# A change to a kernel

A Trainium2 kernel in Tile. Each change is traced through the code before it is run; then its result is given, and at the end why.

## The inputs

From the reference program:

~~~python
kernel_name = 'mk_adj_preln_d2_adj_64_eb52b3'
_drawn_inputs = setup_inputs
def setup_inputs(seed: int = 0):
    np.random.seed(seed)
    _w = jnp.asarray
    def _rec_inputs():
        import jax
        import jax.numpy as jnp
        _gk = jax.random.key(seed)
        x = -0.006082 + 1.001 * jax.random.normal(jax.random.fold_in(_gk, 1), (128, 128, 64), jnp.float32)
        _a = jax.random.bernoulli(jax.random.fold_in(_gk, 2), 0.0625, (128, 128, 128))
        _a = jnp.logical_or(_a, jnp.swapaxes(_a, -1, -2))
        _a = jnp.logical_or(_a, jnp.eye(128, dtype=bool))
        _af = _a.astype(jnp.float32)
        _af = _af * jax.random.uniform(jax.random.fold_in(_gk, 3), (128, 128, 128), jnp.float32, 0.05, 4.42607)
        adj = _af
        return x, adj
    x, adj = _rec_inputs()
    def _L0_gnn_setup():
        import jax, jax.numpy as jnp
        import numpy as np
        key = jax.random.key(seed)
        ks = jax.random.split(key, 6)
        B, N, F, H, O = (2, 512, 64, 192, 64)
        x = jax.random.normal(ks[0], (B, N, F), dtype=jnp.float32)
        adj = jax.random.normal(ks[1], (B, N, N), dtype=jnp.float32)
        W1 = jax.random.normal(ks[2], (2 * F, H), dtype=jnp.float32) * (1.0 / np.sqrt(2 * F))
        b1 = jax.random.normal(ks[3], (H,), dtype=jnp.float32) * 0.02
        W2 = jax.random.normal(ks[4], (H, O), dtype=jnp.float32) * (1.0 / np.sqrt(H))
        b2 = jax.random.normal(ks[5], (O,), dtype=jnp.float32) * 0.02
        return {'x': x, 'adj': adj, 'W1': W1, 'b1': b1, 'W2': W2, 'b2': b2}
    _L0_gnn_all = _L0_gnn_setup()
    _L0_gnn_in = {k: v for k, v in _L0_gnn_all.items() if k in ('W1', 'b1', 'W2', 'b2', )}
    del _L0_gnn_all
    def _L1_gnn_setup():
        import jax, jax.numpy as jnp
        import numpy as np
        B, N, F_IN, F_OUT = (32, 2048, 64, 64)
        key = jax.random.key(seed)
        k1, k2, k3 = jax.random.split(key, 3)
        vertices = jax.random.normal(k1, (B, N, F_IN), dtype=jnp.float32)
        g_mat = jax.random.uniform(k2, (B, N, N), dtype=jnp.float32)
        W = jax.random.normal(k3, (F_OUT, F_IN), dtype=jnp.float32) * (1.0 / np.sqrt(F_IN))
        return {'vertices': vertices, 'g_mat': g_mat, 'W': W}
    _L1_gnn_all = _L1_gnn_setup()
    _L1_gnn_in = {k: v for k, v in _L1_gnn_all.items() if k in ('W', )}
    del _L1_gnn_all
    return {
        "x": x,
        "adj": adj,
        "L0_gnn_W1": _L0_gnn_in["W1"],
        "L0_gnn_b1": _L0_gnn_in["b1"],
        "L0_gnn_W2": _L0_gnn_in["W2"],
        "L0_gnn_b2": _L0_gnn_in["b2"],
        "L1_gnn_W": _L1_gnn_in["W"],
    }
def setup_inputs(seed=0):
    import zlib
    import numpy as np
    out = dict(_drawn_inputs(seed))
    spreads = {}
    factors = {}
    for name, (base, spread) in spreads.items():
        noise = np.random.default_rng([zlib.crc32(name.encode()), seed]).standard_normal(out[name].shape)
        drawn = base * np.exp(spread * noise) if base else spread * noise
        out[name] = jnp.asarray(drawn.astype(out[name].dtype))
    for name, factor in factors.items():
        out[name] = (out[name] * factor).astype(out[name].dtype)
    return out
~~~

## The kernel

This version passes the check below. Parts that the changes do not touch are left out, as marked.

~~~python
from contextlib import ExitStack
import concourse.bass as bass
import concourse.tile as tile
from concourse import mybir
from concourse.masks import make_identity, make_upper_triangular
from concourse._compat import with_exitstack
F32 = mybir.dt.float32
F16 = mybir.dt.float16
BF16 = mybir.dt.bfloat16
I32 = mybir.dt.int32
AF = mybir.ActivationFunctionType
ALU = mybir.AluOpType
AX = mybir.AxisListType
PSUM = bass.MemoryType.PSUM
DRAM = bass.MemoryType.DRAM
P = 128
F = 64
H = 192
O = 64
# ... lines 20 to 30 stand in the diff
OV0 = 1024.0
@with_exitstack
def tile_kernel(ctx: ExitStack, tc: tile.TileContext, x, adj, W1, b1, W2, b2, W, out):
# ... lines 34 to 41 stand in the diff
    pz = pctx.enter_context(tc.tile_pool(name="pz", bufs=3, space=PSUM))
    px = pctx.enter_context(tc.tile_pool(name="px", bufs=2, space=PSUM))
    def ct(shape, dt, name):
        return const.tile(shape, dt, tag=name, name=name)
    prep_ctx = ExitStack()
# ... lines 47 to 49 left out
    def misc(shape, dt, name):
        return px.tile(shape, dt, tag="px", name=name)
    ident = ct([P, P], F32, "ident")
    make_identity(nc, ident)
    ident16 = ct([P, P], F16, "ident16")
    nc.vector.tensor_copy(ident16, ident)
    tri = ct([P, P], F16, "tri")
    make_upper_triangular(nc, tri, 1.0, diag=True)
    nc.vector.memset(tri[0:64, 64:128], 0.0)
    nc.vector.scalar_tensor_tensor(tri, ident, POS0, tri, ALU.mult, ALU.add)
    half = ct([P, 2], F16, "half")
# ... lines 61 to 63 left out
    iop = ct([P, 1], F32, "iop")
    nc.gpsimd.iota(iop, [[0, 1]], base=0, channel_multiplier=1, allow_small_or_imprecise_dtypes=True)
    ec = ct([P, 32], F16, "ec")
    nc.gpsimd.iota(ec, [[1, 32]], base=int(OV0 + POS0) + CAP + 1, channel_multiplier=0, allow_small_or_imprecise_dtypes=True)
    eps = ct([P, 1], F32, "eps")
    nc.gpsimd.memset(eps, EPS)
    w1 = pt_([P, H], F32, "w1")
    wa = pt_([P, H], F32, "wa")
    wb = pt_([P, H], F32, "wb")
    b1b = pt_([P, H], F32, "b1b")
# ... lines 74 to 113 left out
    nc.vector.tensor_scalar(w2b, w2b, sic[:, 1:2], None, ALU.mult)
    pw = misc([P, P], F32, "pw")
    nc.tensor.transpose(pw, wl, ident)
    nc.vector.tensor_copy(wlt, pw)
    def split2(hi, lo, src):
        nc.vector.tensor_copy(hi, src)
        nc.vector.tensor_tensor(lo, src, hi, ALU.subtract)
    wA = ct([P, 2, H], F16, "wA")
    wC = ct([P, 2, H], F16, "wC")
    nc.vector.tensor_tensor(wa, wa, wb, ALU.add)
    nc.vector.tensor_tensor(wa, wa, sc, ALU.mult)
    split2(wA[:, 0, :], wA[:, 1, :], wa)
    nc.vector.scalar_tensor_tensor(wb, wb, -1.0, sc, ALU.mult, ALU.mult)
    split2(wC[:, 0, :], wC[:, 1, :], wb)
    nc.vector.tensor_tensor(b1b, b1b, sc, ALU.mult)
    bh = pt_([P, 2, H], F16, "bh")
    split2(bh[:, 0, :], bh[:, 1, :], b1b)
    bpat = pt_([P, H], F16, "bpat")
    nc.vector.tensor_scalar(bpat, bh[:, 0, :], ident[:, 2 * RB : 2 * RB + 1], None, ALU.mult)
    nc.vector.scalar_tensor_tensor(
        bpat, bh[:, 1, :], ident[:, 2 * RB + 1 : 2 * RB + 2], bpat, ALU.mult, ALU.add
# ... lines 135 to 138 left out
    nc.vector.tensor_tensor(b2r, b2b, b2h[:, 0, :], ALU.subtract)
    nc.vector.tensor_copy(b2h[:, 1, :], b2r)
    nc.vector.tensor_tensor(b2r, b2r, b2h[:, 1, :], ALU.subtract)
    nc.vector.tensor_copy(b2h[:, 2, :], b2r)
    b2p = ct([P, O], BF16, "b2p")
    nc.vector.tensor_scalar(b2p, b2h[:, 0, :], ident[:, 0:1], None, ALU.mult)
    for i in (1, 2):
        nc.vector.scalar_tensor_tensor(
# ... lines 147 to 166 stand in the diff
        AS.append(t)
    pat = pt_([P, P], F16, "pat")
    ones2 = pt_([P, 1], F32, "ones2")
    nc.vector.tensor_tensor(
        ones2, ident[:, 2 * RB : 2 * RB + 1], ident[:, 2 * RB + 1 : 2 * RB + 2], ALU.add
    )
    for c0, n in BLK:
        nc.vector.tensor_tensor(pat[:, c0 : c0 + n], ident[:, 0:n], ident[:, RB : RB + n], ALU.add)
    nc.vector.tensor_scalar(pat, pat, ones2, None, ALU.add)
    seg_at, seg_e = [], []
    at = e = 0
    for c, w in SEGS:
        seg_at.append(at)
        seg_e.append(e)
        at += c * w
        e += c
# ... lines 183 to 205 stand in the diff
        nc.vector.tensor_scalar(room[:, 0:w], room[:, 0:w], float(c), None, ALU.add)
    prep_ctx.close()
    flagD = tc.dram_tile([1, B], F32, name="flagD")
# ... lines 209 to 215 stand in the diff
        g = t * G + i * HG
        nc.sync.dma_start(d["adj", i], adj[g : g + HG].rearrange("b j k -> j b k"))
    def s0_adjt(t, i):
        d = groups[t]
        a = sp.tile([P, HG, P], F32, tag="adjT", name=f"adjT{t}_{i}", bufs=2)
        pt = misc([P, HG, P], F32, f"pt{t}_{i}")
        for q in range(HG):
            nc.tensor.transpose(pt[:, q, :], d["adj", i][:, q, :], ident)
        nc.scalar.activation(a, pt, AF.Copy)
        if i == 0:
            d["adjD"] = dr.tile([P, G, P], F32, tag="adjD", name=f"adjD{t}", bufs=10)
            d["WD"] = dr.tile([P, G, P], F16, tag="WD", name=f"WD{t}", bufs=10)
        nc.sync.dma_start(d["adjD"][:, i * HG : (i + 1) * HG, :], a)
        d["maskT", i] = sp.tile([P, HG, P], F16, tag="maskT", name=f"maskT{t}_{i}", bufs=2)
        nc.vector.tensor_scalar(d["maskT", i], a, 0.0, None, ALU.is_gt)
    def s0_w(t, i):
        d = groups[t]
        w = sp.tile([P, HG, P], F16, tag="Ws", name=f"Ws{t}_{i}", bufs=2)
        pt = misc([P, HG, P], F32, f"pW{t}_{i}")
        for q in range(HG):
            nc.tensor.matmul(pt[:, q, :], d["maskT", i][:, q, :], tri, start=True, stop=True)
# ... lines 237 to 244 stand in the diff
        for q in range(HG):
# ... lines 246 to 252 stand in the diff
        nc.vector.tensor_scalar(T, X, float(CAP), float(CAP), ALU.max, ALU.subtract)
        nc.vector.tensor_scalar(C, X, float(CAP), None, ALU.min)
        b["f"] = sp.tile([P, sb], F16, tag="f", name=f"f{n}", bufs=2)
        nc.vector.tensor_scalar(b["f"], T[:, :, 0], OV0, None, ALU.add)
        o = sp.tile([P, sb], F32, tag="o", name=f"o{n}", bufs=1)
        nc.vector.tensor_tensor(o, T[:, :, 0], T[:, :, 1], ALU.add)
        k1 = sp.tile([P, sb], F32, tag="k1", name=f"k1{n}", bufs=1)
        nc.vector.scalar_tensor_tensor(k1, C[:, :, 0], 16.0, C[:, :, 1], ALU.mult, ALU.add)
        nc.vector.scalar_tensor_tensor(k1, o, 256.0, k1, ALU.mult, ALU.add)
        key = sp.tile([P, sb], F32, tag="key", name=f"key{n}", bufs=1)
        nc.vector.tensor_scalar(key, k1, 128.0, iop, ALU.mult, ALU.add)
        pk = misc([sb, P], F32, f"pk{n}")
        nc.tensor.transpose(pk, key, ident)
        b["ks"] = sp.tile([sb, P], F32, tag="ks", name=f"ks{n}", bufs=1)
        nc.vector.tensor_copy(b["ks"], pk)
        b["st"] = sp.tile([sb, P], F32, tag="st", name=f"st{n}", bufs=1)
    def s0_sort(n, i):
        b = batches[n]
        s = b["st"][:, 8 * i : 8 * i + 8]
        nc.vector.max(out=s, in_=b["ks"])
        if i < P // 8 - 1:
            nc.vector.match_replace(
# ... lines 275 to 310 stand in the diff
            b["jD"][i * G : (i + 1) * G, :]
            .rearrange("g r -> (g r)")
            .unsqueeze(0)
            .to_broadcast([P, G * P]),
        )
        d["W"] = sp.tile([P, G, P], F16, tag="W", name=f"W{t}", bufs=2)
# ... lines 317 to 329 stand in the diff
        nc.scalar.activation(d["permT"][:, i * HG : (i + 1) * HG, :], pt, AF.Copy)
    def norm(src, name):
        shape = [P, G, F]
        sm = sp.tile([P, G], F32, tag="sm", name=f"sm{name}")
        nc.vector.tensor_reduce(sm, src, AX.X, ALU.add)
        mean = sp.tile([P, G], F32, tag="mean", name=f"mean{name}")
        nc.vector.tensor_scalar(mean, sm, 1.0 / F, None, ALU.mult)
# ... lines 337 to 343 stand in the diff
        nc.scalar.activation(sd, vs, AF.Sqrt, bias=eps, scale=1.0 / F)
        rs = sp.tile([P, G], F32, tag="rs", name=f"rs{name}")
        nc.vector.reciprocal(rs, sd)
        xn = sp.tile(shape, F32, tag="xn", name=f"xn{name}", bufs=1)
        nc.gpsimd.tensor_tensor(xn, xc, rs.unsqueeze(2).to_broadcast(shape), ALU.mult)
# ... lines 349 to 355 stand in the diff
        xn = norm(d["x"], f"a{t}")
        d["hp"] = sp.tile([P, G, 2, F], F16, tag="hp", name=f"hp{t}", bufs=1)
        nc.scalar.activation(d["hp"][:, :, 0, :], xn, AF.Relu)
# ... lines 359 to 426 stand in the diff
        nc.vector.tensor_scalar(ov[:, :, 64:128], d["W"][:, :, 64:128], thr, None, ALU.is_ge)
        nc.vector.tensor_tensor(
            ov[:, :, 64:128],
            ov[:, :, 64:128],
            b["f"][:, i * G : (i + 1) * G].unsqueeze(2).to_broadcast([P, G, 64]),
            ALU.mult,
        )
        d["WT"] = sp.tile([P, G, P], F16, tag="WT", name=f"WT{t}", bufs=2)
# ... lines 435 to 455 stand in the diff
        o = sp.tile([P, 4, HG, P], F16, tag="OH", name=f"OH{t}_{hf}_{b}", bufs=6)
# ... lines 457 to 463 stand in the diff
        o = sp.tile([P, HG, NT], F16, tag="OH", name=f"OH{t}_{hf}_4", bufs=6)
        d["OH", hf, 4] = o
        v = OV0 + POS0 + CAP + 1
        for (c, w), a, e in zip(SEGS, seg_at, seg_e):
            if c * w * HG > 200 or c == 1:
# ... lines 469 to 475 stand in the diff
                    )
# ... lines 477 to 506 stand in the diff
                for (c, w), at in zip(SEGS, seg_at):
                    k = min(w, r0 + n) - r0
                    if k <= 0:
                        continue
                    if k == w and c * w == k * c and r0 == 0:
                        if run is None:
                            run = [at, at + c * w]
                        else:
                            run[1] = at + c * w
                    else:
                        todo.append((at, c, w, k))
                for at, c, w, k in todo:
# ... lines 519 to 529 stand in the diff
        n = max(len(o) for o in ops_list)
        for i in range(n):
            for ops in ops_list:
                if i < len(ops):
                    o, l, r, st = ops[i]
                    nc.tensor.matmul(o, l, r, start=st, stop=i == len(ops) - 1)
    def bank(unit, b):
        t, hf, u = unit["id"]
        z = pz.tile([P, 2, 512], F32, tag="z", name=f"z{t}_{hf}_{u}_{b}")
        if u < 2:
            for i in range(2):
                emit([gather(t, hf, b, z[:, i, :], slice(0, P), 2 * u + i, 0, P)])
        else:
            for i in range(2):
                emit(
                    [
                        gather(t, hf, b, z[:, i, :], slice(0, 64), 2 * i, P, 64),
# ... lines 547 to 554 stand in the diff
            acc = unit[b - 2].rearrange("p g d r -> p (g d r)")
            nc.vector.scalar_tensor_tensor(
                acc, z.rearrange("p g c -> p (g c)"), 0.0, acc, ALU.max, ALU.add
            )
        else:
            acc = unit[0]
            for (c, w), at in zip(SEGS, seg_at):
                zz = z[:, :, at : at + c * w]
                if c == 1:
                    ac = acc[:, :, 0, 0:w]
                    nc.vector.scalar_tensor_tensor(ac, zz, 0.0, ac, ALU.max, ALU.add)
                else:
                    ac = acc[:, :, 0 :: 4 // c, 0:w]
                    nc.vector.scalar_tensor_tensor(
                        ac, zz.rearrange("p g (c w) -> p g c w", c=c), 0.0, ac, ALU.max, ALU.add
                    )
    def fold(unit):
# ... lines 572 to 580 stand in the diff
            g = hf * HG + 2 * u
            dst = d["F0"][:, g : g + 2, :]
        else:
# ... lines 584 to 591 stand in the diff
            b["gD"][i * G : (i + 1) * G, :]
            .rearrange("g r -> (g r)")
# ... lines 594 to 601 stand in the diff
        d = groups[t]
        py = misc([P, G // 2, P], F32, f"py{t}")
        f0 = d["F0"].rearrange("p (q i) r -> p q i r", i=2)
        dd = d["D"].rearrange("p (q i) r -> p q i r", i=2)
        for i in range(2):
            s = slice(i * 64, (i + 1) * 64)
            nc.tensor.matmul(py[s], b2p[0:3, :], dd[:, :, i, :], start=True, stop=False)
            nc.tensor.matmul(py[s], w2a, f0[:, :, i, :], start=False, stop=False)
        nc.tensor.matmul(py, w2b, d["F1"], start=False, stop=True)
        d["yT"] = sp.tile([P, G // 2, P], F32, tag="yT", name=f"yT{t}", bufs=1)
        nc.scalar.activation(d["yT"], py, AF.Copy)
    def s4_yr(t):
        d = groups[t]
        py = misc([P, G // 2, P], F32, f"pyr{t}")
# ... lines 616 to 622 stand in the diff
        nc.scalar.activation(y[:, 1, :], r, AF.Copy)
        nc.gpsimd.tensor_tensor(y[:, 2, :], r, y[:, 1, :], ALU.subtract)
        d["y3"] = y
    def s4_x1(t):
        d = groups[t]
        pu = misc([P, G, F], F32, f"pu{t}")
        for g in range(G):
            for p in range(3):
                nc.tensor.matmul(
                    pu[:, g, :],
                    d["permT"][:, g, :],
                    d["y3"][:, p, g * 64 : (g + 1) * 64],
# ... lines 635 to 647 stand in the diff
        for g in range(G):
            s = slice((g % 2) * F, (g % 2 + 1) * F)
# ... lines 650 to 663 stand in the diff
            d["x1"].rearrange("p g f -> p (g f)"),
            ALU.add,
        )
        nc.sync.dma_start(out[t * G : (t + 1) * G].rearrange("b n o -> n b o"), ot)
    def S0A(t):
        L = []
        for i in range(2):
            L.append(lambda i=i: s0_load(t, i))
            L.append(lambda i=i: s0_adjt(t, i))
            L.append(lambda i=i: s0_w(t, i))
            L.append(lambda i=i: s0_x(t, i))
        return L
    def S0B(n):
        L = [lambda: s0_key(n)]
# ... lines 678 to 700 stand in the diff
        L.append(lambda: s2_tail(t, hf))
# ... lines 702 to 746 stand in the diff
                for i, f in enumerate(l):
                    merged.append(((i + 0.5) / n, f))
            merged.sort(key=lambda a: a[0])
            merged = [f for _, f in merged]
            steps = []
            for u in range(3):
                unit = {"id": (t, hf, u)}
                steps.append((bank, unit, 0))
                if prev is not None:
                    steps.append((bank, prev, 4))
                    steps.append((fold, prev))
                for b in range(1, 4):
                    steps.append((bank, unit, b))
                prev = unit
            done = 0
            for i, s in enumerate(steps):
# ... lines 763 to 769 left out
    for f in S4(NGR - 1):
# ... lines 771 to 778 left out
    flf = ft([1, B], "flf")
# ... lines 780 to 784 left out
    def dense_norm(src, h):
# ... lines 786 to 788 left out
        xc = ft([P, F], "xc")
        nc.vector.tensor_scalar(xc, src, sm, None, ALU.subtract)
        sq = ft([P, F], "sq")
# ... lines 792 to 799 left out
    def dense(g):
        xt = ft([P, F], "xt")
        nc.sync.dma_start(xt, x[bass.ds(g, 1)].rearrange("a n f -> n (a f)"))
        at = ft([P, P], "at")
# ... lines 804 to 821 left out
        hT = ft([F, P], "hT")
# ... lines 823 to 850 left out
        py = pf.tile([P, P], F32, tag="pa", name="fb_py")
# ... lines 852 to 854 left out
        x1 = ft([P, F], "x1")
        nc.vector.tensor_tensor(x1, py[:, 0:O], xt, ALU.add)
        h2 = ft([P, F], "h2")
        dense_norm(x1, h2)
        pg = pf.tile([P, P], F32, tag="pa", name="fb_pg")
        nc.tensor.matmul(pg[0:F, :], h2, atT, start=True, stop=True)
        ag = ft([F, P], "ag")
        nc.vector.tensor_copy(ag, pg[0:F, :])
        po = pf.tile([P, P], F32, tag="pa", name="fb_po")
        nc.tensor.matmul(po[:, 0:O], ag, wlt[0:F, 0:F], start=True, stop=True)
        ot = ft([P, F], "ot")
        nc.vector.tensor_tensor(ot, po[:, 0:O], x1, ALU.add)
        nc.sync.dma_start(out[bass.ds(g, 1)].rearrange("a n f -> n (a f)"), ot)
    any_over = nc.values_load(tot[0:1, 0:1], min_val=0, max_val=P)
    with tc.If(any_over > 0):
        with tc.For_i(0, B, 1) as g:
# ... lines 871 to 875 left out
def kernel(**inputs):
    import numpy as _np
    import concourse.bacc as _bacc
    import concourse.tile as _tile
# ... lines 880 to 882 left out
    arrays, args = {}, []
    for name in _INS:
        a = _np.ascontiguousarray(inputs[name])
        arrays[f"in_{name}_dram"] = a
        args.append(nc.dram_tensor(f"in_{name}_dram", a.shape, _mybir.dt.from_np(a.dtype), kind="ExternalInput").ap())
    for i, (shape, dtype) in enumerate(_OUTS):
        dt = _mybir.dt.from_np(_np.dtype(dtype))
        args.append(nc.dram_tensor(f"out_{i}_dram", shape, dt, kind="ExternalOutput").ap())
    with _tile.TileContext(nc) as tc:
        tile_kernel(tc, *args)
    r = _run(nc, [arrays], core_ids=[0])
    got = tuple(r.results[0][f"out_{i}_dram"] for i in range(len(_OUTS)))
    return got[0]
~~~

## The check

Each version is built for the chip and then run in the instruction-level simulator with its race detector on. The run must end, and the outputs must be finite and agree with the reference within bounds. A version can fail by a data race, a semaphore race, a deadlock, NaN or inf, wrong values, a read of memory that it has not written, or a refusal by the build. The simulator fills memory that was never written with NaN and refuses most reads of bytes that still belong to an earlier tile. Tile gives a tile its slot at its first write; tiles of one tag take their slots in the order in which the code first writes them, while other ready work may be reordered; a deadlock over slots is found when the kernel is built. The race detector takes semaphore waits and drains, with what follows from them, as order. Queue order serves between TensorE's matmuls and transposes, except in the row-tile case below; on another engine it does not order a compute instruction's write after an earlier compute instruction's read, whatever the distance. It also counts as data races, when nothing orders them, two engines on one PSUM bank and 32-partition quadrant, reads included; two matmuls from different row tiles of one tiling mode into one bank and quadrant; and two Pool instructions in which different Q7 cores both read or both write the same 16 partitions, the cores being counted from each operand's start partition. A wait on an engine's compute instruction covers its earlier compute instructions. Most reads of SBUF or PSUM bytes last written under another tensor's name are refused, padding included.

## Change 1, to the kernel above

~~~diff
--- before.py
+++ after.py
@@ -20,11 +20,12 @@
 EPS = 1e-5
 G = 8
 HG = 4
-SB = 32
+FIRST = 32
+ACT3 = (2,)
 CAP = 8
 RB = 47
 BLK = ((0, 47), (47, 47), (94, 34))
-SEGS = ((1, 108), (1, 94), (2, 74), (2, 40), (2, 20), (4, 8), (4, 2))
+SEGS = ((2, 106), (2, 72), (2, 38), (2, 20), (4, 8), (4, 2))
 NT = 512
 NEG = -32768.0
 POS0 = 256.0
@@ -34,8 +35,12 @@
     nc = tc.nc
     B = x.shape[0]
     NGR = B // G
-    sb = min(SB, B)
-    GPB = sb // G
+    NH = 2 * NGR
+    sizes = [min(FIRST, B)]
+    if B > FIRST:
+        sizes.append(B - FIRST)
+    first = [sum(sizes[:n]) // G for n in range(len(sizes))]
+    batch_of = [n for n, z in enumerate(sizes) for _ in range(z // G)]
     const = ctx.enter_context(tc.tile_pool(name="const", bufs=1))
     dr = ctx.enter_context(tc.tile_pool(name="dr", bufs=2, space=DRAM))
     pctx = ctx.enter_context(ExitStack())
@@ -147,20 +152,20 @@
             b2p, b2h[:, i, :], ident[:, i : i + 1], b2p, ALU.mult, ALU.add
         )
     AS = []
-    for i in range(2):
-        t = ct([P, G, 3, H], F16, f"AS{i}")
-        nc.gpsimd.memset(t, 0.0)
+    for i in range(3):
+        t = ct([P, HG, 3, H], F16, f"AS{i}")
+        nc.gpsimd.memset(t[0:64], 0.0)
         nc.scalar.activation(
             t[64:96],
-            bpat[64:96, :].unsqueeze(1).unsqueeze(1).to_broadcast([32, G, 3, H]),
+            bpat[64:96, :].unsqueeze(1).unsqueeze(1).to_broadcast([32, HG, 3, H]),
             AF.Copy,
         )
         nc.scalar.activation(
             t[96:128],
-            ident[96:128, 96 + i * G : 96 + (i + 1) * G]
+            ident[96:128, 96 + i * HG : 96 + (i + 1) * HG]
             .unsqueeze(2)
             .unsqueeze(2)
-            .to_broadcast([32, G, 3, H]),
+            .to_broadcast([32, HG, 3, H]),
             AF.Copy,
             scale=NEG,
         )
@@ -183,23 +188,21 @@
     NE = e
     assert at <= NT
     NTU = at
+    NM = 2 * CAP * P
     MA = []
     for i in range(2):
-        t = ct([P, 2, CAP, P], F16, f"MAm{i}")
+        t = ct([P, NM + NT], F16, f"MA{i}")
         nc.vector.tensor_copy(
-            t.rearrange("p a b r -> p (a b) r"), pat.unsqueeze(1).to_broadcast([P, 2 * CAP, P])
+            t[:, 0:NM].rearrange("p (a r) -> p a r", r=P),
+            pat.unsqueeze(1).to_broadcast([P, 2 * CAP, P]),
         )
-        u = ct([P, NT], F16, f"MAt{i}")
-        nc.vector.memset(u, 0.0)
+        u = t[:, NM:]
         for (c, w), a in zip(SEGS, seg_at):
             nc.vector.tensor_copy(
                 u[:, a : a + c * w].rearrange("p (c w) -> p c w", c=c),
                 pat[:, 0:w].unsqueeze(1).to_broadcast([P, c, w]),
             )
-        MA.append((t, u))
-    CSR = [ct([P, 3, P], F16, f"cs{i}") for i in range(2)]
-    for t in CSR:
-        nc.vector.memset(t, 0.0)
+        MA.append((t[:, 0:NM].rearrange("p (a e r) -> p a e r", a=2, e=CAP), u, t))
     room = ct([P, P], F16, "room")
     nc.vector.memset(room, 0.0)
     for c, w in SEGS:
@@ -209,7 +212,7 @@
     work = ctx.enter_context(ExitStack())
     sp = work.enter_context(tc.tile_pool(name="sp", bufs=2))
     groups = [dict() for _ in range(NGR)]
-    batches = [dict() for _ in range(NGR // GPB)]
+    batches = [dict() for _ in sizes]
     def s0_load(t, i):
         d = groups[t]
         d["adj", i] = sp.tile([P, HG, P], F32, tag="adj", name=f"adj{t}_{i}", bufs=2)
@@ -237,8 +240,9 @@
         nc.scalar.activation(w, pt, AF.Copy)
         nc.sync.dma_start(d["WD"][:, i * HG : (i + 1) * HG, :], w)
     def s0_x(t, i):
-        d, b = groups[t], batches[t // GPB]
-        k = t % GPB
+        n = batch_of[t]
+        d, b, sb = groups[t], batches[n], sizes[n]
+        k = t - first[n]
         if k == 0 and i == 0:
             b["X"] = sp.tile([P, sb, 2], F32, tag="X", name=f"X{t}", bufs=2)
         pt = misc([P, HG, 2], F32, f"pX{t}_{i}")
@@ -246,7 +250,7 @@
             nc.tensor.matmul(pt[:, q, :], d["maskT", i][:, q, :], half, start=True, stop=True)
         nc.vector.tensor_copy(b["X"][:, k * G + i * HG : k * G + (i + 1) * HG, :], pt)
     def s0_key(n):
-        b = batches[n]
+        b, sb = batches[n], sizes[n]
         X = b["X"]
         T = sp.tile([P, sb, 2], F32, tag="T", name=f"T{n}", bufs=1)
         C = sp.tile([P, sb, 2], F32, tag="C", name=f"C{n}", bufs=1)
@@ -275,36 +279,63 @@
                 out=b["ks"], in_to_replace=s, in_values=b["ks"], imm_value=-1.0
             )
     def s0_dec(n):
-        b = batches[n]
+        b, sb = batches[n], sizes[n]
         ki = sp.tile([sb, P], I32, tag="ki", name=f"ki{n}", bufs=1)
         nc.vector.tensor_copy(ki, b["st"])
-        di = sp.tile([sb, 4, P], I32, tag="di", name=f"di{n}", bufs=1)
+        di = sp.tile([sb, 4, P], I32, tag="jb", name=f"di{n}", bufs=1)
         nc.vector.tensor_scalar(di[:, 0, :], ki, 127, None, ALU.bitwise_and)
-        nc.vector.tensor_scalar(
-            di[:, 1, :], ki, 7, 15, ALU.logical_shift_right, ALU.bitwise_and
-        )
-        nc.vector.tensor_scalar(
-            di[:, 2, :], ki, 11, 15, ALU.logical_shift_right, ALU.bitwise_and
-        )
+        for i, sh in ((1, 11), (2, 7)):
+            nc.vector.tensor_scalar(
+                di[:, i, :], ki, sh, 15, ALU.logical_shift_right, ALU.bitwise_and
+            )
         nc.vector.tensor_scalar(di[:, 3, :], ki, 15, None, ALU.logical_shift_right)
-        df = sp.tile([sb, 4, P], F16, tag="df", name=f"df{n}", bufs=2)
+        df = sp.tile([sb, 4, P], F16, tag="df", name=f"df{n}", bufs=1)
         nc.vector.tensor_copy(df, di)
         b["df"] = df
+        b["jD"] = dr.tile([sb, P], F16, tag="jD", name=f"jD{n}", bufs=2)
+        nc.sync.dma_start(b["jD"], df[:, 0, :])
+    def s0_ind(n, i):
+        b, sb = batches[n], sizes[n]
+        df = b["df"]
+        if i == 0:
+            b["ind"] = sp.tile([sb, NM + NT], F16, tag="ind", name=f"ind{n}", bufs=1)
+            if NTU < NT:
+                nc.vector.memset(b["ind"][:, NM + NTU :], 0.0)
+        m = b["ind"][:, 0:NM].rearrange("p (a e r) -> p a e r", a=2, e=CAP)
+        u = b["ind"][:, NM:]
+        if i < CAP // 2:
+            for e in (2 * i, 2 * i + 1):
+                nc.vector.tensor_scalar(m[:, :, e, :], df[:, 1:3, :], float(e), None, ALU.is_le)
+        else:
+            i -= CAP // 2
+            (c, w), a, e = SEGS[i], seg_at[i], seg_e[i]
+            for k in range(c):
+                nc.vector.tensor_scalar(
+                    u[:, a + k * w : a + (k + 1) * w],
+                    df[:, 3, 0:w],
+                    float(e + k),
+                    None,
+                    ALU.is_le,
+                )
+    def s0_end(n):
+        b, sb = batches[n], sizes[n]
+        df = b["df"]
+        b["iD"] = dr.tile([sb, NM + NT], F16, tag="iD", name=f"iD{n}", bufs=2)
+        nc.sync.dma_start(b["iD"], b["ind"])
+        dg = sp.tile([sb, P], BF16, tag="dg", name=f"dg{n}", bufs=1)
+        nc.vector.tensor_tensor(dg, df[:, 1, :], df[:, 2, :], ALU.add)
+        nc.vector.tensor_tensor(dg, dg, df[:, 3, :], ALU.add)
+        b["gD"] = dr.tile([sb, P], BF16, tag="gD", name=f"gD{n}", bufs=2)
+        nc.sync.dma_start(b["gD"], dg)
         over = sp.tile([sb, P], F16, tag="over", name=f"over{n}", bufs=1)
         nc.vector.tensor_tensor(over, df[:, 3, :], room[0:sb, :], ALU.subtract)
         fl = sp.tile([sb, 1], F32, tag="fl", name=f"fl{n}", bufs=1)
         nc.vector.tensor_reduce(fl, over, AX.X, ALU.max)
-        nc.sync.dma_start(flagD[:, n * sb : (n + 1) * sb].rearrange("o g -> g o"), fl)
-        dg = sp.tile([sb, P], BF16, tag="dg", name=f"dg{n}", bufs=1)
-        nc.vector.tensor_tensor(dg, df[:, 1, :], df[:, 2, :], ALU.add)
-        nc.vector.tensor_tensor(dg, dg, df[:, 3, :], ALU.add)
-        b["jD"] = dr.tile([sb, P], F16, tag="jD", name=f"jD{n}", bufs=2)
-        b["gD"] = dr.tile([sb, P], BF16, tag="gD", name=f"gD{n}", bufs=2)
-        nc.sync.dma_start(b["jD"], df[:, 0, :])
-        nc.sync.dma_start(b["gD"], dg)
+        g0 = first[n] * G
+        nc.sync.dma_start(flagD[:, g0 : g0 + sb].rearrange("o g -> g o"), fl)
     def s1_perm(t):
-        d, b = groups[t], batches[t // GPB]
-        i = t % GPB
+        d, b = groups[t], batches[batch_of[t]]
+        i = t - first[batch_of[t]]
         jb = sp.tile([P, G, P], F16, tag="jb", name=f"jb{t}", bufs=1)
         nc.sync.dma_start(
             jb.rearrange("p g r -> p (g r)"),
@@ -317,13 +348,10 @@
         nc.sync.dma_start(d["W"], d["WD"])
         d["perm"] = sp.tile([P, G, P], F16, tag="perm", name=f"perm{t}", bufs=2)
         nc.vector.tensor_scalar(d["perm"], jb, iop, None, ALU.is_equal)
-        d["cs"] = CSR[t % 2]
-        r0 = 96 + (t % 2) * G
-        nc.sync.dma_start(d["cs"][r0 : r0 + G, :, :], b["df"][i * G : (i + 1) * G, 1:4, :])
     def s1_permt(t, i):
         d = groups[t]
         if i == 0:
-            d["permT"] = sp.tile([P, G, P], BF16, tag="permT", name=f"permT{t}", bufs=3)
+            d["permT"] = sp.tile([P, G, P], BF16, tag="permT", name=f"permT{t}", bufs=2)
         pt = misc([P, HG, P], F16, f"pp{t}_{i}")
         for q in range(HG):
             nc.tensor.transpose(pt[:, q, :], d["perm"][:, i * HG + q, :], ident16)
@@ -337,7 +365,7 @@
         xc = sp.tile(shape, F32, tag="xc", name=f"xc{name}", bufs=1)
         nc.gpsimd.tensor_tensor(xc, src, mean.unsqueeze(2).to_broadcast(shape), ALU.subtract)
         sq = sp.tile(shape, F32, tag="sq", name=f"sq{name}", bufs=1)
-        nc.gpsimd.tensor_tensor(sq, xc, xc, ALU.mult)
+        nc.scalar.activation(sq, xc, AF.Square)
         vs = sp.tile([P, G], F32, tag="vs", name=f"vs{name}")
         nc.vector.tensor_reduce(vs, sq, AX.X, ALU.add)
         sd = sp.tile([P, G], F32, tag="sd", name=f"sd{name}")
@@ -349,7 +377,7 @@
         return xn
     def s1_load(t):
         d = groups[t]
-        d["x"] = sp.tile([P, G, F], F32, tag="x", name=f"x{t}", bufs=2)
+        d["x"] = sp.tile([P, G, F], F32, tag="x", name=f"x{t}", bufs=1)
         nc.sync.dma_start(d["x"], x[t * G : (t + 1) * G].rearrange("b n f -> n b f"))
     def s1_norm(t):
         d = groups[t]
@@ -359,68 +387,53 @@
         nc.vector.scalar_tensor_tensor(
             d["hp"][:, :, 1, :], xn, 0.0, d["hp"][:, :, 0, :], ALU.max, ALU.subtract
         )
-    def s1_ht(t, q):
+    def s1_ht(t, hf, q):
         d = groups[t]
         if q == 0:
-            d["hT"] = sp.tile([P, G, 2, P], F16, tag="hT", name=f"hT{t}", bufs=1)
-        pt = misc([P, 2, 2, P], F32, f"ph{t}_{q}")
+            d["hT", hf] = sp.tile([P, HG, 2, P], F16, tag="hT", name=f"hT{t}_{hf}", bufs=2)
+        pt = misc([P, 2, 2, P], F32, f"ph{t}_{hf}_{q}")
         for i in range(2):
-            g = 2 * q + i
+            g = hf * HG + 2 * q + i
             l = d["hp"][:, g, :, :].rearrange("p a f -> p (a f)")
             nc.tensor.matmul(pt[:, i, 0, :], l, ident16, start=True, stop=True)
             nc.tensor.matmul(pt[:, i, 1, :], l, d["perm"][:, g, :], start=True, stop=True)
-        nc.scalar.activation(d["hT"][:, 2 * q : 2 * q + 2, :, :], pt, AF.Copy)
-    def s1_ac(t, g):
-        d = groups[t]
-        if g == 0:
-            d["pC"] = sp.tile([P, G, 2, H], F16, tag="pC", name=f"pC{t}", bufs=2)
-        if g % HG == 0:
-            d["pA"] = sp.tile([P, HG, 2, H], F16, tag="pA", name=f"pA{t}_{g}", bufs=2)
-        pp = misc([P, 2, H], F32, f"pac{t}_{g}")
+        nc.scalar.activation(d["hT", hf][:, 2 * q : 2 * q + 2, :, :], pt, AF.Copy)
+    def s1_ac(t, hf, q):
+        d = groups[t]
+        if q == 0:
+            d["pt", hf] = sp.tile([P, HG, 2, 2, H], F16, tag="pt", name=f"pt{t}_{hf}", bufs=3)
+        o = d["pt", hf][:, q]
+        pp = misc([P, 2, H], F32, f"pac{t}_{hf}_{q}")
         for i, w in ((0, wC), (1, wA)):
             for p in range(2):
                 nc.tensor.matmul(
-                    pp[:, 1 - i, :], d["hT"][:, g, i, :], w[:, p, :], start=p == 0, stop=p == 1
+                    pp[:, i, :], d["hT", hf][:, q, i, :], w[:, p, :], start=p == 0, stop=p == 1
                 )
-        for j, q in ((0, d["pA"][:, g % HG]), (1, d["pC"][:, g])):
-            nc.scalar.activation(q[:, 0, :], pp[:, j, :], AF.Copy)
-            nc.vector.tensor_tensor(q[:, 1, :], pp[:, j, :], q[:, 0, :], ALU.subtract)
-    def s1_stack(t, i):
-        d = groups[t]
-        s = slice(i * HG, (i + 1) * HG)
-        if i == 0:
-            d["CS"] = sp.tile([P, G, 2, H], F16, tag="CS", name=f"CS{t}", bufs=2)
+        nc.scalar.activation(o[:, 0], pp, AF.Copy)
+        nc.vector.tensor_tensor(o[:, 1], pp, o[:, 0], ALU.subtract)
+    def s1_stack(t, hf):
+        d, b = groups[t], batches[batch_of[t]]
+        hh = 2 * t + hf
+        src = d["pt", hf]
+        cs = d["CS", hf] = sp.tile([P, HG, 2, H], F16, tag="CS", name=f"CS{t}_{hf}", bufs=3)
         for p in range(2):
             for kb in range(2):
                 nc.sync.dma_start(
-                    d["CS"][p * 64 : (p + 1) * 64, s, kb, :],
-                    d["pC"][kb * 64 : (kb + 1) * 64, s, p, :],
+                    cs[p * 64 : (p + 1) * 64, :, kb, :], src[kb * 64 : (kb + 1) * 64, :, p, 0, :]
                 )
-            for b, (r0, n) in enumerate(BLK):
+            for i, (r0, n) in enumerate(BLK):
                 nc.sync.dma_start(
-                    AS[t % 2][p * RB : p * RB + n, s, b, :], d["pA"][r0 : r0 + n, :, p, :]
+                    AS[hh % 3][p * RB : p * RB + n, :, i, :], src[r0 : r0 + n, :, p, 1, :]
                 )
-    def s1_invalid(t):
-        d = groups[t]
-        m, u = MA[t % 2]
-        s = slice(96, 128)
-        for kb in range(2):
-            for e in range(CAP):
-                nc.vector.tensor_scalar(
-                    m[s, kb, e, :], d["cs"][s, 1 - kb, :], float(e), None, ALU.is_le
-                )
-        for (c, w), a, e in zip(SEGS, seg_at, seg_e):
-            for i in range(c):
-                nc.vector.tensor_scalar(
-                    u[s, a + i * w : a + (i + 1) * w],
-                    d["cs"][s, 2, 0:w],
-                    float(e + i),
-                    None,
-                    ALU.is_le,
-                )
+    def s1_silence(t, hf):
+        b = batches[batch_of[t]]
+        hh = 2 * t + hf
+        g0 = (t - first[batch_of[t]]) * G + hf * HG
+        r0 = 96 + (hh % 3) * HG
+        nc.sync.dma_start(MA[hh % 2][2][r0 : r0 + HG, :], b["iD"][g0 : g0 + HG, :])
     def s2_wt(t):
-        d, b = groups[t], batches[t // GPB]
-        i = t % GPB
+        d, b = groups[t], batches[batch_of[t]]
+        i = t - first[batch_of[t]]
         ov = sp.tile([P, G, P], F16, tag="ov", name=f"ov{t}", bufs=1)
         thr = POS0 + CAP + 1
         nc.vector.tensor_scalar(ov[:, :, 0:64], d["W"][:, :, 0:64], thr, OV0, ALU.is_ge, ALU.mult)
@@ -435,21 +448,22 @@
         nc.vector.tensor_tensor(d["WT"], ov, d["W"], ALU.add)
     def s2_pos(t, hf, q):
         d = groups[t]
-        g = hf * HG + q
         if q == 0:
-            d["pm", hf] = sp.tile([P, HG, 3, P], F16, tag="pm", name=f"pm{t}_{hf}", bufs=1)
-        pt = misc([P, 3, P], F32, f"pm{t}_{g}")
-        for kb in range(2):
-            for p in range(2):
-                nc.tensor.matmul(
-                    pt[p * 64 : (p + 1) * 64, kb, :],
-                    d["W"][:, g, kb * 64 : (kb + 1) * 64],
-                    d["perm"][:, g, :],
-                    start=True,
-                    stop=True,
-                )
-        nc.tensor.matmul(pt[:, 2, :], d["WT"][:, g, :], d["perm"][:, g, :], start=True, stop=True)
-        nc.scalar.activation(d["pm", hf][:, q, :, :], pt, AF.Copy)
+            d["pn", hf] = sp.tile([P, HG, 2, P], F16, tag="pn", name=f"pn{t}_{hf}", bufs=1)
+        pt = misc([P, 2, 2, P], F32, f"pm{t}_{hf}_{q}")
+        for i in range(2):
+            g = hf * HG + 2 * q + i
+            nc.tensor.matmul(pt[:, i, 0, :], d["W"][:, g, :], d["perm"][:, g, :], start=True, stop=True)
+            nc.tensor.matmul(pt[:, i, 1, :], d["WT"][:, g, :], d["perm"][:, g, :], start=True, stop=True)
+        nc.scalar.activation(d["pn", hf][:, 2 * q : 2 * q + 2, :, :], pt, AF.Copy)
+        if q == 1:
+            d["pm", hf] = sp.tile([P, 2, HG, P], F16, tag="pm", name=f"pm{t}_{hf}", bufs=2)
+            for kb in range(2):
+                for p in range(2):
+                    nc.sync.dma_start(
+                        d["pm", hf][p * 64 : (p + 1) * 64, kb, :, :],
+                        d["pn", hf][kb * 64 : (kb + 1) * 64, :, 0, :],
+                    )
     def s2_main(t, hf, b):
         d = groups[t]
         kb, dh = b // 2, b % 2
@@ -457,7 +471,7 @@
         d["OH", hf, b] = o
         for i in range(4):
             nc.vector.tensor_scalar(
-                o[:, i], d["pm", hf][:, :, kb, :], POS0 + 4 * dh + i + 1, None, ALU.is_equal
+                o[:, i], d["pm", hf][:, kb, :, :], POS0 + 4 * dh + i + 1, None, ALU.is_equal
             )
     def s2_tail(t, hf):
         d = groups[t]
@@ -469,7 +483,7 @@
                 for i in range(c):
                     nc.vector.tensor_scalar(
                         o[:, :, a + i * w : a + (i + 1) * w],
-                        d["pm", hf][:, :, 2, 0:w],
+                        d["pn", hf][:, :, 1, 0:w],
                         v + e + i,
                         None,
                         ALU.is_equal,
@@ -477,30 +491,29 @@
             else:
                 nc.vector.tensor_tensor(
                     o[:, :, a : a + c * w].rearrange("p g (c w) -> p g c w", c=c),
-                    d["pm", hf][:, :, 2, 0:w].unsqueeze(2).to_broadcast([P, HG, c, w]),
+                    d["pn", hf][:, :, 1, 0:w].unsqueeze(2).to_broadcast([P, HG, c, w]),
                     ec[:, e : e + c].unsqueeze(1).unsqueeze(3).to_broadcast([P, HG, c, w]),
                     ALU.is_equal,
                 )
     def gather(t, hf, b, zt, part, gi, h0, hn):
         d = groups[t]
-        g = hf * HG + gi
         hs = slice(h0, h0 + hn)
         ops = []
-        m, u = MA[t % 2]
-        a = AS[t % 2]
+        m, u, _ = MA[(2 * t + hf) % 2]
+        a = AS[(2 * t + hf) % 3]
         if b < 4:
             kb, dh = b // 2, b % 2
             o = d["OH", hf, b]
-            ops.append((zt[part], d["CS"][:, g, kb, hs], o[:, :, gi, :], True))
+            ops.append((zt[part], d["CS", hf][:, gi, kb, hs], o[:, :, gi, :], True))
             zv = zt[part].rearrange("p (d r) -> p d r", d=4)
             for bi, (r0, n) in enumerate(BLK):
                 ops.append(
-                    (zv[:, :, r0 : r0 + n], a[:, g, bi, hs], m[:, kb, 4 * dh : 4 * dh + 4, r0 : r0 + n], False)
+                    (zv[:, :, r0 : r0 + n], a[:, gi, bi, hs], m[:, kb, 4 * dh : 4 * dh + 4, r0 : r0 + n], False)
                 )
         else:
             o = d["OH", hf, 4]
             for p in range(2):
-                ops.append((zt[part][:, 0:NTU], d["pC"][:, g, p, hs], o[:, gi, 0:NTU], p == 0))
+                ops.append((zt[part][:, 0:NTU], d["pt", hf][:, gi, p, 0, hs], o[:, gi, 0:NTU], p == 0))
             for bi, (r0, n) in enumerate(BLK):
                 run = None
                 todo = []
@@ -519,11 +532,11 @@
                     zz = zt[part][:, at : at + c * w].rearrange("p (c w) -> p c w", c=c)
                     uu = u[:, at : at + c * w].rearrange("p (c w) -> p c w", c=c)
                     ops.append(
-                        (zz[:, :, r0 : r0 + k], a[:, g, bi, hs], uu[:, :, r0 : r0 + k], False)
+                        (zz[:, :, r0 : r0 + k], a[:, gi, bi, hs], uu[:, :, r0 : r0 + k], False)
                     )
                 if run is not None:
                     ops.append(
-                        (zt[part][:, run[0] : run[1]], a[:, g, bi, hs], u[:, run[0] : run[1]], False)
+                        (zt[part][:, run[0] : run[1]], a[:, gi, bi, hs], u[:, run[0] : run[1]], False)
                     )
         return ops
     def emit(ops_list):
@@ -547,8 +560,10 @@
                         gather(t, hf, b, z[:, i, :], slice(64, P), 2 * i + 1, P, 64),
                     ]
                 )
-        if b < 2:
-            acc = sp.tile([P, 2, 4, P], F32, tag=f"acc{b}", name=f"acc{b}_{t}_{hf}_{u}", bufs=2)
+        if b < 2 or (b == 2 and u in ACT3):
+            acc = sp.tile(
+                [P, 2, 4, P], F32, tag=f"acc{b}", name=f"acc{b}_{t}_{hf}_{u}", bufs=3 if b < 2 else 1
+            )
             unit[b] = acc
             nc.scalar.activation(acc.rearrange("p g d r -> p (g d r)"), z.rearrange("p g c -> p (g c)"), AF.Relu)
         elif b < 4:
@@ -572,9 +587,11 @@
         t, hf, u = unit["id"]
         d = groups[t]
         if "F0" not in d:
-            d["F0"] = sp.tile([P, G, P], F32, tag="F0", name=f"F0_{t}", bufs=2)
-            d["F1"] = sp.tile([P, G // 2, P], F32, tag="F1", name=f"F1_{t}", bufs=2)
+            d["F0"] = sp.tile([P, G, P], F32, tag="F0", name=f"F0_{t}", bufs=1)
+            d["F1"] = sp.tile([P, G // 2, P], F32, tag="F1", name=f"F1_{t}", bufs=1)
         a, b = unit[0], unit[1]
+        if 2 in unit:
+            nc.gpsimd.tensor_tensor(b, b, unit[2], ALU.add)
         nc.gpsimd.tensor_tensor(a, a, b, ALU.add)
         nc.gpsimd.tensor_tensor(b[:, :, 0:2, :], a[:, :, 0:2, :], a[:, :, 2:4, :], ALU.add)
         if u < 2:
@@ -584,8 +601,8 @@
             dst = d["F1"][:, 2 * hf : 2 * hf + 2, :]
         nc.gpsimd.tensor_tensor(dst, b[:, :, 0, :], b[:, :, 1, :], ALU.add)
     def s4_load(t):
-        d, b = groups[t], batches[t // GPB]
-        i = t % GPB
+        d, b = groups[t], batches[batch_of[t]]
+        i = t - first[batch_of[t]]
         d["D"] = sp.tile([3, G, P], BF16, tag="D", name=f"D{t}", bufs=1)
         nc.sync.dma_start(
             d["D"].rearrange("p g r -> p (g r)"),
@@ -594,8 +611,8 @@
             .unsqueeze(0)
             .to_broadcast([3, G * P]),
         )
-        d["xr"] = sp.tile([P, G, F], F32, tag="xr", name=f"xr{t}", bufs=1)
-        nc.sync.dma_start(d["xr"], x[t * G : (t + 1) * G].rearrange("b n f -> n b f"))
+        d["x1"] = sp.tile([P, G, F], F32, tag="x1", name=f"x1{t}", bufs=2)
+        nc.sync.dma_start(d["x1"], x[t * G : (t + 1) * G].rearrange("b n f -> n b f"))
         d["adjL"] = sp.tile([P, G, P], F32, tag="adjL", name=f"adjL{t}", bufs=1)
         nc.sync.dma_start(d["adjL"], d["adjD"])
     def s4_y(t):
@@ -616,7 +633,7 @@
         for q in range(G // 2):
             nc.tensor.transpose(py[:, q, :], d["yT"][:, q, :], ident)
         y = sp.tile([P, 3, 512], BF16, tag="y3", name=f"y3{t}", bufs=1)
-        r = sp.tile([P, 512], F32, tag="yres", name=f"yres{t}", bufs=1)
+        r = sp.tile([P, 512], F32, tag="sq", name=f"yres{t}", bufs=1)
         pf = py.rearrange("p q r -> p (q r)")
         nc.scalar.activation(y[:, 0, :], pf, AF.Copy)
         nc.vector.tensor_tensor(r, pf, y[:, 0, :], ALU.subtract)
@@ -635,13 +652,12 @@
                     start=p == 0,
                     stop=p == 2,
                 )
-        d["x1"] = sp.tile([P, G, F], F32, tag="x1", name=f"x1{t}", bufs=2)
-        nc.vector.tensor_tensor(d["x1"], pu, d["xr"], ALU.add)
+        nc.vector.tensor_tensor(d["x1"], pu, d["x1"], ALU.add)
     def s4_norm(t):
         d = groups[t]
         xn = norm(d["x1"], f"b{t}")
-        d["h2"] = sp.tile([P, G, F], F32, tag="h2", name=f"h2{t}", bufs=1)
-        nc.scalar.activation(d["h2"], xn, AF.Relu)
+        nc.scalar.activation(xn, xn, AF.Relu)
+        d["h2"] = xn
     def s4_agg(t):
         d = groups[t]
         pg = misc([P, G // 2, P], F32, f"pg{t}")
@@ -650,14 +666,14 @@
             nc.tensor.matmul(
                 pg[s, g // 2, :], d["h2"][:, g, :], d["adjL"][:, g, :], start=True, stop=True
             )
-        d["ag"] = sp.tile([P, G // 2, P], F32, tag="ag", name=f"ag{t}", bufs=1)
+        d["ag"] = sp.tile([P, G // 2, P], F32, tag="yT", name=f"ag{t}", bufs=1)
         nc.scalar.activation(d["ag"], pg, AF.Copy)
     def s4_out(t):
         d = groups[t]
         po = misc([P, G // 2, P], F32, f"po{t}")
         for q in range(G // 2):
             nc.tensor.matmul(po[:, q, :], d["ag"][:, q, :], wlt, start=True, stop=True)
-        ot = sp.tile([P, G, F], F32, tag="ot", name=f"ot{t}", bufs=1)
+        ot = d["x1"]
         nc.vector.tensor_tensor(
             ot.rearrange("p g f -> p (g f)"),
             po.rearrange("p q r -> p (q r)"),
@@ -678,23 +694,30 @@
         for i in range(P // 8):
             L.append(lambda i=i: s0_sort(n, i))
         L.append(lambda: s0_dec(n))
+        for i in range(CAP // 2 + len(SEGS)):
+            L.append(lambda i=i: s0_ind(n, i))
+        L.append(lambda: s0_end(n))
         return L
-    def S1(t):
-        L = [lambda: (s1_load(t), s1_perm(t)), lambda: s1_norm(t)]
-        for q in range(G // 2):
-            L.append(lambda q=q: s1_ht(t, q))
-        for g in range(G):
-            L.append(lambda g=g: s1_ac(t, g))
-            if g % HG == HG - 1:
-                L.append(lambda i=g // HG: s1_stack(t, i))
-        L.append(lambda: s1_invalid(t))
-        for i in range(2):
-            L.append(lambda i=i: s1_permt(t, i))
-        L.append(lambda: s2_wt(t))
+    def S1A(t):
+        return [
+            lambda: s1_load(t),
+            lambda: s1_perm(t),
+            lambda: s1_norm(t),
+            lambda: s2_wt(t),
+            lambda: s1_permt(t, 0),
+            lambda: s1_permt(t, 1),
+        ]
+    def S1B(t, hf):
+        L = []
+        for q in range(HG // 2):
+            L.append(lambda q=q: s1_ht(t, hf, q))
+        for q in range(HG):
+            L.append(lambda q=q: s1_ac(t, hf, q))
+        L.append(lambda: s1_stack(t, hf))
         return L
     def S2(t, hf):
-        L = []
-        for q in range(HG):
+        L = [lambda: s1_silence(t, hf)]
+        for q in range(HG // 2):
             L.append(lambda q=q: s2_pos(t, hf, q))
         for b in range(4):
             L.append(lambda b=b: s2_main(t, hf, b))
@@ -702,45 +725,43 @@
         return L
     def S4(t):
         return [lambda f=f: f(t) for f in (s4_load, s4_y, s4_yr, s4_x1, s4_norm, s4_agg, s4_out)]
-    for i in range(GPB):
-        for f in S0A(i):
+    def run(L):
+        for f in L:
             f()
-    for f in S0B(0):
-        f()
-    for f in S1(0):
-        f()
-    for f in S2(0, 0):
-        f()
+    for i in range(sizes[0] // G):
+        run(S0A(i))
+    run(S0B(0))
+    run(S1A(0))
+    run(S1B(0, 0))
+    run(S2(0, 0))
+    run(S1B(0, 1))
     if NGR > 1:
-        l = S1(1)
-        for f in l[: (len(l) + 1) // 2]:
-            f()
+        run(S1A(1))
+    plan = [[] for _ in range(NH)]
+    for hh in range(NH):
+        t, hf = divmod(hh, 2)
+        if hh + 1 < NH:
+            plan[hh].append(S2((hh + 1) // 2, (hh + 1) % 2))
+        if hh + 2 < NH:
+            plan[hh].append(S1B((hh + 2) // 2, (hh + 2) % 2))
+        if hf == 1 and t + 2 < NGR:
+            plan[hh].append(S1A(t + 2))
+        if t > 0:
+            l = S4(t - 1)
+            k = (len(l) + 1) // 2
+            plan[hh].append(l[:k] if hf == 0 else l[k:])
+    for n in range(1, len(sizes)):
+        h1 = 2 * first[n] - 4
+        h0 = max(0, 2 * first[n - 1] - 4 + 1) if n > 1 else 0
+        L = [f for t in range(first[n], first[n] + sizes[n] // G) for f in S0A(t)]
+        for i in range(h0, h1):
+            k0, k1 = ((j - h0) * len(L) // (h1 - h0) for j in (i, i + 1))
+            plan[i].append(L[k0:k1])
+        plan[h1].append(S0B(n))
     prev = None
-    carry = []
     for t in range(NGR):
         for hf in range(2):
-            hh = 2 * t + hf
-            bg = []
-            if t > 0:
-                l = S4(t - 1)
-                k = (len(l) + 1) // 2
-                bg.append(l[:k] if hf == 0 else l[k:])
-            nb = (t // GPB + 1)
-            if nb < len(batches):
-                p = hh - 2 * GPB * (nb - 1)
-                if p < GPB:
-                    bg.append(S0A(nb * GPB + p))
-                elif p == GPB:
-                    bg.append(S0B(nb))
-            if hf == 1 and t + 2 < NGR:
-                l = S1(t + 2)
-                bg.append(l[: (len(l) + 1) // 2])
-            elif hf == 0 and t + 1 < NGR:
-                l = S1(t + 1)
-                bg.append(l[(len(l) + 1) // 2 :])
-            nx = (t, 1) if hf == 0 else (t + 1, 0)
-            if nx[0] < NGR:
-                bg.append(S2(*nx))
+            bg = plan[2 * t + hf]
             merged = []
             for l in bg:
                 n = len(l)
~~~

### Trace

1. Hunks in order.
 - Constants: `SEGS` drops its width-1 entries; batches become 32 and 96 graphs.
 - `AS`: three tiles of `HG` groups, memset only on rows 0-63. `MA`: one tile `[P, NM + NT]`, its memset removed; `CSR` removed.
 - `s0_dec`/`s0_ind`/`s0_end`: `di` moves to tag `jb`, shift order changes, indicators go through `ind` to DRAM `iD`.
 - `s1_perm` loses `cs`. `permT` goes from `bufs=3` to `bufs=2`. `sq` moves to ACT. `x` gets one buffer.
 - `s1_ht`, `s1_ac`, `s1_stack` work by half: tags `hT` 2, `pt` 3, `CS` 3. `s1_silence` replaces `s1_invalid`.
 - `s2_pos`: tags `pn` 1, `pm` 2. `gather` is reindexed. Tag `acc2` is new, `F0`/`F1` get one buffer.
 - S4: `x1` loaded in place, `yres` in tag `sq`, `ag` in tag `yT`, `h2` is `xn`, `ot` is `x1`.
 - The schedule becomes `plan`.

2. Do the new segments leave columns unwritten without the memset? Widths are 212, 144, 76, 40, 32, 8, with starts 0, 212, 356, 432, 472, 504 and end 512. `NTU = 512 = NT`, so `MA`'s tail and `ind` are fully written. `e` ends at 16. `s0_ind` runs 4 + 6 trips: e = 0..7, then six segments. In `gather` block 0, widths 106 and 72 go to `todo`, and 38, 20, 8, 2 form the run [356, 512]. The first op covers 0:512 with start True. Closed.

3. Does `AS` keep unwritten rows? Rows 0-63 come from the memset, 64-95 from `bpat`, 96-127 from `ident`. The stack DMA with p = 1, n = 47 reaches row 93. All bytes have writers. For i = 2 the ident columns are 104..107. Closed.

4. Does the new order of `df` match? The key holds C0 at bit 11 and C1 at bit 7. The old code read `cs[1 - kb]`, so kb = 0 took shift 11. Now `df[:, 1]` is shift 11 and feeds `m[:, 0]`. Same meaning.

5. Can `s1_silence(hh+1)` spoil the previous half's tail, which is still to be gathered? It writes `MA[(hh+1)%2]`, which half hh-1 also used, at rows `96 + ((hh+1)%3)*4`. Half hh-1 multiplies with `AS[(hh-1)%3]`, whose NEG rows are `96 + ((hh-1)%3)*4`. For hh = 1: written rows are 104..107, and half 0 has NEG at 96..99. The other rows meet zeros. The values are finite, so this closes.
 `s1_stack(hh+2)` writes `AS[(hh-1)%3]`. Its merge key is 6.5/7 and the `prev` tail bank is step 1 of 18, so it should fall after it; the dispatch lines are left out.

6. Space. Changes in bytes per partition: `AS` -4608, `CSR` -1536, `ind` +5120, `CS` -3072, `pn`/`pm` +3072, `acc` +12288, `F0`/`F1` -6144, `x`, `xr`, `ot`, `h2`, `ag`, `yres`, `di` -14336, `permT` -2048, `df` -1024. `pC` + `pA` = 18432 equals `pt` 3 × 6144. The net is -12288. The batch tiles grow with 96 graphs by about 3 KiB, so SBUF use falls. PSUM: z takes 3 × 2 banks and px 2, which is 8.

7. Shared tags with one slot. `yres`/`sq`: 2048 bytes each, and `yres` is last read in `s4_yr`. `ag`/`yT`: `yT` is last read by the transposes of `s4_yr`, before `ag`. `di`/`jb`: both 2048 bytes, `di` is last read by the copy into `df`.

8. `h2 = xn` with tag `xn` at one slot: can `s1_norm` block `s4_agg`? In an odd half hh = 2t+1, S4(t-1) gives norm 0.167, agg 0.5, and S1A(t+2) gives norm 0.417. The new `xn` waits for agg. Does a px tile ahead of `pg` need that `xn`? In this plan `s1_ht` belongs to half hh+2, that is graph group t+1, whose `hp` is older. The group t+2 tiles `pp` need `perm`, not `xn`. This one closes.

9. `permT` at two slots. First write: `nc.scalar.activation(d["permT"][:, i * HG : (i + 1) * HG, :], pt, AF.Copy)`. Last read: the matmuls of `s4_x1(t)` into `pu`. By hand:
 - Prologue: `run(S1A(0))` and `run(S1A(1))` write permT0 and permT1, filling both slots.
 - plan[0]: t = 0, hf = 0, no S1A and no S4.
 - plan[1]: `if hf == 1 and t + 2 < NGR` with NGR = 16 appends S1A(2). `if t > 0` is false, so no S4.
 - plan[2]: t = 1, hf = 0, appends the first four of S4(0), `s4_x1(0)` among them.
 So permT2 is first written in the code of half 1, while permT0's reader stands in half 2. Three live tiles meet two slots.

10. Is that only a delay, since other ready work may pass? The source of the permT2 copy is `pt = misc([P, HG, P], F16, f"pp{t}_{i}")`, in tag px with `bufs=2`.
 - `pp2_0` is written by the transposes and cannot be released before its copy into permT2.
 - `pp2_1` takes the second px slot and also waits for a copy into permT2.
 - Every later px tile (among them the `ph`, `pm`, `py`, `pyr` and `pu0` tiles of half 2) must be first written after these two, and no px slot is left.
 - `pu0` is where `s4_x1(0)` puts its product, and those matmuls are the readers that would release permT0.

11. Could the left-out interleaving lines move `s4_x1(0)` ahead? They merge one half's plan; S4(0) is in plan[2] and S1A(2) in plan[1]. Unless a half's work is carried over, the order stands, and `carry` is removed by the diff. Reordering by priority does not help, because px tiles keep code order. Each edge is a data or slot dependency:
 pu0 → px slot → copy of pp2_0 → permT2 slot → release of permT0 → matmuls into pu0.
 That is a cycle. The old schedule had `permT` with three buffers, so permT2 had a slot while permT0 lived.

12. Remaining places. `F0` at one slot: F0 of group t+1 is first written in fold(u=0) of half 2t+2, executed when the next bank group starts, and F0 of group t is read by `s4_y(t)` in plan[2t+2]. The fold is GpSimd work on SBUF. It may hold `acc0`/`acc1` slots (three) for a while, and `s4_y` needs only px and F0/F1, so this looks like a delay. The in-place `x1` and ACT `Square` are legal operands in SBUF.

13. Weighing: data, indices and space close. The cycle of steps 9 to 11 does not depend on timing, and a cycle over slots is met while the kernel is built, before any simulated value. The forecast is a deadlock found at build, through `permT` at two buffers and the two px tiles held by `s1_permt(2, 0)` and `s1_permt(2, 1)`.

Verdict before the run: it deadlocks (chance of passing: 4 in 100).

### Result

The version deadlocked.

~~~text
DeadlockException: Deadlock detected!
Tile adjL1_3083 (needed by I-3084, InstDMACopy from kernel.py::617) is waiting for a slot of tag 'adjL' of pool 'sp' (bufs=1); all of that tag's slots are held by adjL0_1911.
Tile x12_4000 (needed by I-4001, InstDMACopy from kernel.py::615) is waiting for a slot of tag 'x1' of pool 'sp' (bufs=2); all of that tag's slots are held by x10_1909, x11_3081.
Tile x4_3561 (needed by I-3562, InstDMACopy from kernel.py::381) is waiting for a slot of tag 'x' of pool 'sp' (bufs=1); all of that tag's slots are held by x3_2466.
Tile W3_2551 (needed by I-2552, InstDMACopy from kernel.py::348) is waiting for a slot of tag 'W' of pool 'sp' (bufs=2); all of that tag's slots are held by W1_739, W2_1399.
Tile D1_3079 (needed by I-3080, InstDMACopy from kernel.py::607) is waiting for a slot of tag 'D' of pool 'sp' (bufs=1); all of that tag's slots are held by D0_1907.
Tile perm3_2553 (needed by I-2554, InstTensorScalarPtr from kernel.py::350) is waiting for a slot of tag 'perm' of pool 'sp' (bufs=2); all of that tag's slots are held by perm1_741, perm2_1401.
Tile permT2_1678 (needed by I-1684, InstActivation from kernel.py::358) is waiting for a slot of tag 'permT' of pool 'sp' (bufs=2); all of that tag's slots are held by permT0_567, permT1_768.
Tile pW9_1_1810 (needed by I-1811, InstMatmult from kernel.py::239) is waiting for a slot of tag 'px' of pool 'px' (bufs=2); all of that tag's slots are held by pp2_0_1679, pp2_1_1764.
Tile F0_1_2069 (needed by I-2073, InstTensorTensor from kernel.py::602) is waiting for a slot of tag 'F0' of pool 'sp' (bufs=1); all of that tag's slots are held by F0_0_946.
Tile adj11_0_2011 (needed by I-2012, InstDMACopy from kernel.py::220) is waiting for a slot of tag 'adj' of pool 'sp' (bufs=2); all of that tag's slots are held by adj10_0_1834, adj10_1_1937.
If the tiles on a line above must be live at the same time, raise bufs= for their tag or give some of them another tag.
[cut]
~~~

## Trying a fix

Steps 9 to 11: permT2 finds permT0 and permT1 in both slots while pp2_0 and pp2_1 hold px. It needs three buffers. Twelve groups of S0A now fill plan[0] to plan[3]; the diff also raises `adjD` and `WD` from ten to NGR.

~~~diff
--- before.py
+++ after.py
@@ -227,6 +227,6 @@
         nc.scalar.activation(a, pt, AF.Copy)
         if i == 0:
-            d["adjD"] = dr.tile([P, G, P], F32, tag="adjD", name=f"adjD{t}", bufs=10)
-            d["WD"] = dr.tile([P, G, P], F16, tag="WD", name=f"WD{t}", bufs=10)
+            d["adjD"] = dr.tile([P, G, P], F32, tag="adjD", name=f"adjD{t}", bufs=NGR)
+            d["WD"] = dr.tile([P, G, P], F16, tag="WD", name=f"WD{t}", bufs=NGR)
         nc.sync.dma_start(d["adjD"][:, i * HG : (i + 1) * HG, :], a)
         d["maskT", i] = sp.tile([P, HG, P], F16, tag="maskT", name=f"maskT{t}_{i}", bufs=2)
@@ -352,5 +352,5 @@
         d = groups[t]
         if i == 0:
-            d["permT"] = sp.tile([P, G, P], BF16, tag="permT", name=f"permT{t}", bufs=2)
+            d["permT"] = sp.tile([P, G, P], BF16, tag="permT", name=f"permT{t}", bufs=3)
         pt = misc([P, HG, P], F16, f"pp{t}_{i}")
         for q in range(HG):
~~~

Three permT slots cover groups t, t+1 and t+2 until s4_x1(t). That returns 2048 bytes per partition, inside step 6's saving. F0 stays at one slot: s4_y likely precedes the next fold. Left-out merging lines and values remain the risk, so passing is likely but not sure. Chance of passing: 77 in 100.

The patched version passed the check.

The run confirms that the build now ends and the outputs agree; it was not run on a chip. The patch cures the slot cycle and gives up the cut of `permT`, 2048 bytes per partition. The rest of the change stays. No run tested the `adjD` and `WD` hunk alone. The forecast's order of `s4_y` before the next fold was a guess at left-out merging lines.

## Why change 1 failed

The deciding rule, first writes of one tag in code order, comes from the stated check: a blocked copy whose source keeps a slot of `px` also blocks the later `px` tiles of its own releaser. Before the change, a third `permT` buffer kept the copy from waiting.

The old schedule loaded one group per half, not three.

On a chip. The build stops while the instructions are being ordered, so no program exists and nothing reaches a chip.

The trace in hindsight. The forecast was right, and steps 9 to 11 decided it by the real cause.

Step 1 is false: "drops its width-1 entries". The loops unpack `(c, w)`, so the dropped entries have count 1 and widths 108 and 94.

The byte sums of step 6 recount to -12288. Steps 5 and 11 lean on left-out interleaving lines; the printed deadlock settles step 11. Step 12 is false where it says that `s4_y` needs only px and F0/F1: it also reads `D`, which `s4_load` fills, and writes `yT`. Step 12's doubt over F0 is settled: `F0_1` does wait in the message, and the patched version passes with that single slot.

To carry over. When a change cuts `bufs` of a tag, or moves a tile's first write or last read to another step of a software pipeline, list the halves of each tile's first write and last read, and check whether the blocked write, directly or through other waits, keeps slots of a shared tag that the last reader still needs.
